# Start-up order on ScalarE and TensorE, and row-group placement of the dense-context operands of the first tower layer

A Trainium2 kernel in raw Bass, reviewed for correctness before it was run.

## The reference

~~~python
import numpy as np
import jax
import jax.numpy as jnp
def _softmax(x, axis=-1):
    return jax.nn.softmax(x, axis=axis)
def _gelu(x):
    return jax.nn.gelu(x, approximate=True)
def _silu(x):
    return jax.nn.silu(x)
def _sigmoid(x):
    return jax.nn.sigmoid(x)
def _layernorm(x, axis=-1, eps=1e-05):
    m = jnp.mean(x, axis=axis, keepdims=True)
    v = jnp.var(x, axis=axis, keepdims=True)
    return (x - m) / jnp.sqrt(v + eps)
def _scatter_add(tgt, idx, src, axis=0):
    return tgt.at[idx].add(src)
def _segment_sum(src, seg, n):
    return jax.ops.segment_sum(src, seg, n)
kernel_name = 'mk_dlrm_tower_d1_rec_r8_2d8ee4'
def setup_inputs(seed: int=0):
    np.random.seed(seed)
    _w = jnp.asarray
    def _rec_inputs():
        import jax
        import jax.numpy as jnp
        _tk = jax.random.key(seed)
        dense_ctx = jax.random.normal(jax.random.fold_in(_tk, 190), (2048, 16), jnp.float32)
        ids = jnp.stack([jax.random.randint(jax.random.fold_in(_tk, 200 + f), (2048,), 0, v, jnp.int32) for f, v in enumerate([12500, 1250, 1250, 125000, 1000, 1250, 12500, 1000, 12500, 125000, 1000, 12500, 1250, 1000, 125000, 1000])], axis=1)
        tbl_0 = 0.05 * jax.random.normal(jax.random.fold_in(_tk, 500 + 0), (12500, 16), jnp.float32)
        tbl_1 = 0.05 * jax.random.normal(jax.random.fold_in(_tk, 500 + 1), (1250, 16), jnp.float32)
        tbl_2 = 0.05 * jax.random.normal(jax.random.fold_in(_tk, 500 + 2), (1250, 16), jnp.float32)
        tbl_3 = 0.05 * jax.random.normal(jax.random.fold_in(_tk, 500 + 3), (125000, 16), jnp.float32)
        tbl_4 = 0.05 * jax.random.normal(jax.random.fold_in(_tk, 500 + 4), (1000, 16), jnp.float32)
        tbl_5 = 0.05 * jax.random.normal(jax.random.fold_in(_tk, 500 + 5), (1250, 16), jnp.float32)
        tbl_6 = 0.05 * jax.random.normal(jax.random.fold_in(_tk, 500 + 6), (12500, 16), jnp.float32)
        tbl_7 = 0.05 * jax.random.normal(jax.random.fold_in(_tk, 500 + 7), (1000, 16), jnp.float32)
        tbl_8 = 0.05 * jax.random.normal(jax.random.fold_in(_tk, 500 + 8), (12500, 16), jnp.float32)
        tbl_9 = 0.05 * jax.random.normal(jax.random.fold_in(_tk, 500 + 9), (125000, 16), jnp.float32)
        tbl_10 = 0.05 * jax.random.normal(jax.random.fold_in(_tk, 500 + 10), (1000, 16), jnp.float32)
        tbl_11 = 0.05 * jax.random.normal(jax.random.fold_in(_tk, 500 + 11), (12500, 16), jnp.float32)
        tbl_12 = 0.05 * jax.random.normal(jax.random.fold_in(_tk, 500 + 12), (1250, 16), jnp.float32)
        tbl_13 = 0.05 * jax.random.normal(jax.random.fold_in(_tk, 500 + 13), (1000, 16), jnp.float32)
        tbl_14 = 0.05 * jax.random.normal(jax.random.fold_in(_tk, 500 + 14), (125000, 16), jnp.float32)
        tbl_15 = 0.05 * jax.random.normal(jax.random.fold_in(_tk, 500 + 15), (1000, 16), jnp.float32)
        _rk = jax.random.fold_in(_tk, 7)
        r_x0 = -0.000233584 + 0.999828 * jax.random.normal(jax.random.fold_in(_rk, 101), (2048, 39, 16), jnp.float32)
        W_top1 = 0.0606339 * jax.random.normal(jax.random.fold_in(_tk, 801), (272, 512), jnp.float32)
        W_top2 = 0.0441942 * jax.random.normal(jax.random.fold_in(_tk, 802), (512, 256), jnp.float32)
        W_top3 = 0.0625 * jax.random.normal(jax.random.fold_in(_tk, 803), (256, 1), jnp.float32)
        b_top1 = jnp.zeros((512,), jnp.float32)
        b_top2 = jnp.zeros((256,), jnp.float32)
        return (dense_ctx, ids, tbl_0, tbl_1, tbl_2, tbl_3, tbl_4, tbl_5, tbl_6, tbl_7, tbl_8, tbl_9, tbl_10, tbl_11, tbl_12, tbl_13, tbl_14, tbl_15, r_x0, W_top1, b_top1, W_top2, b_top2, W_top3)
    dense_ctx, ids, tbl_0, tbl_1, tbl_2, tbl_3, tbl_4, tbl_5, tbl_6, tbl_7, tbl_8, tbl_9, tbl_10, tbl_11, tbl_12, tbl_13, tbl_14, tbl_15, r_x0, W_top1, b_top1, W_top2, b_top2, W_top3 = _rec_inputs()
    def _L0_rec_setup():
        import jax, jax.numpy as jnp
        import numpy as np
        B, S, F, D, K = (1024, 16, 39, 16, 16)
        key = jax.random.key(seed)
        k1, k2, k3, k4, k5 = jax.random.split(key, 5)
        xl = jax.random.normal(k1, (B, S, D), dtype=jnp.float32)
        x0 = jax.random.normal(k2, (B, F, D), dtype=jnp.float32)
        w = jnp.broadcast_to(jnp.eye(D, dtype=jnp.float32), (K, D, D)) + 0.02 * jax.random.normal(k3, (K, D, D), dtype=jnp.float32)
        alpha = jnp.ones((S * F, K), dtype=jnp.float32) + 0.02 * jax.random.normal(k4, (S * F, K), dtype=jnp.float32)
        hv = jnp.ones((K, D, 1), dtype=jnp.float32) + 0.02 * jax.random.normal(k5, (K, D, 1), dtype=jnp.float32)
        return {'xl': xl, 'x0': x0, 'w': w, 'alpha': alpha, 'hv': hv}
    _L0_rec_all = _L0_rec_setup()
    _L0_rec_in = {k: v for k, v in _L0_rec_all.items() if k in ('w', 'alpha', 'hv')}
    del _L0_rec_all
    return {'dense_ctx': dense_ctx, 'ids': ids, 'tbl_0': tbl_0, 'tbl_1': tbl_1, 'tbl_2': tbl_2, 'tbl_3': tbl_3, 'tbl_4': tbl_4, 'tbl_5': tbl_5, 'tbl_6': tbl_6, 'tbl_7': tbl_7, 'tbl_8': tbl_8, 'tbl_9': tbl_9, 'tbl_10': tbl_10, 'tbl_11': tbl_11, 'tbl_12': tbl_12, 'tbl_13': tbl_13, 'tbl_14': tbl_14, 'tbl_15': tbl_15, 'r_x0': r_x0, 'W_top1': W_top1, 'b_top1': b_top1, 'W_top2': W_top2, 'b_top2': b_top2, 'W_top3': W_top3, 'L0_rec_w': _L0_rec_in['w'], 'L0_rec_alpha': _L0_rec_in['alpha'], 'L0_rec_hv': _L0_rec_in['hv']}
def reference(dense_ctx, ids, tbl_0, tbl_1, tbl_2, tbl_3, tbl_4, tbl_5, tbl_6, tbl_7, tbl_8, tbl_9, tbl_10, tbl_11, tbl_12, tbl_13, tbl_14, tbl_15, r_x0, W_top1, b_top1, W_top2, b_top2, W_top3, L0_rec_w, L0_rec_alpha, L0_rec_hv):
    import jax
    import jax.numpy as jnp
    def _L0_rec_ref(xl, x0, w, alpha, hv):
        import jax, jax.numpy as jnp
        import numpy as np
        B, S, F, D, K = (1024, 16, 39, 16, 16)
        b, s, d = xl.shape
        f = x0.shape[1]
        A = jnp.repeat(x0, s, axis=1)
        Bm = jnp.repeat(xl, f, axis=2).reshape(b, s * f, d)
        out = jnp.einsum('bnh,bnd,nk,khd,kd->bkh', A, Bm, alpha, w, hv[..., 0])
        return out
    e = jnp.stack([tbl_0[ids[:, 0]], tbl_1[ids[:, 1]], tbl_2[ids[:, 2]], tbl_3[ids[:, 3]], tbl_4[ids[:, 4]], tbl_5[ids[:, 5]], tbl_6[ids[:, 6]], tbl_7[ids[:, 7]], tbl_8[ids[:, 8]], tbl_9[ids[:, 9]], tbl_10[ids[:, 10]], tbl_11[ids[:, 11]], tbl_12[ids[:, 12]], tbl_13[ids[:, 13]], tbl_14[ids[:, 14]], tbl_15[ids[:, 15]]], axis=1)
    z = _L0_rec_ref(e, r_x0, L0_rec_w, L0_rec_alpha, L0_rec_hv)
    z = z.reshape(z.shape[0], -1)
    h = jnp.concatenate([z, dense_ctx], axis=1)
    h = jnp.maximum(h @ W_top1 + b_top1, 0.0)
    h = jnp.maximum(h @ W_top2 + b_top2, 0.0)
    y = h @ W_top3
    return y
_drawn_inputs = setup_inputs
def setup_inputs(seed=0):
    import zlib
    import numpy as np
    out = dict(_drawn_inputs(seed))
    spreads = {'b_top1': (0.0, 0.1), 'b_top2': (0.0, 0.1)}
    factors = {}
    for name, (base, spread) in spreads.items():
        noise = np.random.default_rng([zlib.crc32(name.encode()), seed]).standard_normal(out[name].shape)
        drawn = base * np.exp(spread * noise) if base else spread * noise
        out[name] = jnp.asarray(drawn.astype(out[name].dtype))
    for name, factor in factors.items():
        out[name] = (out[name] * factor).astype(out[name].dtype)
    return out
~~~

## The kernel before

This version passed the check below.

Parts that the change does not touch are left out, as marked.

~~~python
from contextlib import ExitStack
import concourse.bass as bass
from concourse import mybir
B, F, S, D, K = 2048, 39, 16, 16, 16
P = 128
HB = 256
NH = B // HB
CH = 2 * HB
NCH = B // CH
UNITS = 2 * ((F + 7) // 8)
BT = CH // P
NT = B // P
FT = (F + 7) // 8
HP = D // 2
QH = HP // 2
CW = 8
ZW = 2 * K
H1, H2 = 512, 256
VOCAB = [12500, 1250, 1250, 125000, 1000, 1250, 12500, 1000, 12500, 125000, 1000, 12500, 1250, 1000, 125000, 1000]
TP = 125
HOT = [4, 1, 2, 5, 12, 7, 10, 13, 15]
N_FIRST = 4
N_LAST = 7
KT = {f: VOCAB[f] // TP for f in HOT}
KT_AT = {f: sum(KT[g] for g in HOT[:n]) for n, f in enumerate(HOT)}
KT_ALL = sum(KT.values())
PACKS = [HOT[:N_FIRST], HOT[N_FIRST:]]
TABLE_LOADS = [[(0, 112), (112, TP)], [(0, TP)]]
PACK_K = [sum(KT[f] for f in pack) for pack in PACKS]
SIZES = [(0, 1, 8), (1, 5, 10), (5, 9, 8)]
assert all(KT[f] == size for lo, hi, size in SIZES for f in HOT[lo:hi])
SIZE_OF = {f: n for n, (lo, hi, _) in enumerate(SIZES) for f in HOT[lo:hi]}
SUMS = [[1, 2, 4, 5], [7, 10, 13, 12, 15]]
SUM_RUNS = [[(0, 2, 2, 3)], [(0, 3, 1, 3), (3, 2, 1, 3)]]
LAST_RUNS = [SUM_RUNS[0], [(0, 2, 1, 3), (3, 1, 1, 1)]]
SUM_W = 5 * D
# ... lines 37 to 42 left out
UH = FT
UNIT_OF = [0, 1, 4, 2, 3]
FILL_OF = [0, 0, 1, 2, 2]
FILL_STEPS = [[0, 1], [2], [3, 4]]
FILL_BLOCKS = [[0, 1], [4], [2, 3]]
X_TILES = 3
STEP_TILE = [0, 0, 1, 2, 2]
LAST_STEP = [1, 2, 4]
TILE_LOADS = [1, 2, 1]
TILE_ROWS = [32, 16, 32]
TILE_AT = [0, 64, 32]
X_ROWS = sum(TILE_ROWS)
NX = 5
NPROD = 4
NPLANE = 9
Y_TILES, QT = 4, 32
GATHERED = [[[f for f in fs if f not in HOT[:end_hot(n)]] for fs in ([0, 1, 2, 3, 4, 5, 6], [13, 14, 15], [7, 8, 9, 10, 11, 12])] for n in range(NH)]
FILL_PACK = [max([p for p, pack in enumerate(PACKS[:2]) for f in pack if f < top]) for top in (7, 16, 16)]
# ... lines 61 to 69 left out
WINDOWS = _windows()
# ... lines 71 to 73 left out
EC = max(window_start(f) for f in range(8 * FT)) + CW
assert max(window_start(f) for f in range(16)) + CW <= 7 * D and min(window_start(f) for f in range(32, F)) >= 13 * D
AT_IDENT, AT_H_MASK, AT_K_MASK, AT_ROW = 0, P, 3 * P, 3 * P + K
N_CONSTS = AT_ROW + len(SIZES)
STEPS = UH * NH
BEFORE = -1
PLANES = {}
for _lo, _hi in [(0, N_FIRST), (N_FIRST, len(HOT))]:
    for _k in range(max(KT[f] for f in HOT[_lo:_hi])):
        PLANES.setdefault(BEFORE, []).append((0, *hot_with(_k, _lo, _hi), _k))
PLANES[0] = [PLANES[BEFORE].pop()]
KEEPS = {}
for _n in range(1, NH):
    _steps = range(1, 3) if _n == 1 else range(4, 7) if _n == 2 else range(7, 11) if _n == 3 else range(UH * (_n - 1) - 4, UH * (_n - 1) + 1)
    _most = max(KT.values())
    for _k in range(_most):
        PLANES.setdefault(_steps[_k * len(_steps) // _most], []).append((_n, *hot_with(_k, 0, end_hot(_n)), _k))
    KEEPS[_steps[-1] + (1 if _n == 1 else 2)] = _n
ALL_PLANES = [plane for s in sorted(PLANES) for plane in PLANES[s]]
PLANE_AT = {(n, lo, k): at for at, (n, lo, hi, k) in enumerate(ALL_PLANES)}
PLANES_BY = {n: max(at for at, plane in enumerate(ALL_PLANES) if plane[0] == n) + 1 for n in range(NH)}
FIRST_PLANES = sum(n == 0 and lo < N_FIRST for n, lo, hi, k in ALL_PLANES)
def kept_at(n, p):
    return p + 1 if n == 0 else n + 2
PE_IDS = 4
JOBS = {BEFORE: [("ids", n, j) for n in range(2) for j in range(0, len(HOT), 2)]}
for _n in range(2, PE_IDS):
    for _j in range(0, len(HOT), 2):
        JOBS.setdefault(2 * _n - 3 + _j // 5, []).append(("ids", _n, _j))
FIRST_JOBS = N_FIRST // 2
IDS_JOBS = (len(HOT) + 1) // 2
for _n in range(NH):
    for _t, _job in [(0, ("l1", _n, 0)), (1, ("l1", _n, 1)), (2, ("l2", _n, 0)), (4, ("l2", _n, 1)), (5, ("l3", _n, 0))]:
        JOBS.setdefault(min(UH * (_n + 1) + _t, STEPS), []).append(_job)
for _s in range(UH, STEPS + 1):
    JOBS.get(_s, []).sort(key=lambda job: job[1])
ALL_JOBS = [job for s in sorted(JOBS) for job in JOBS[s]]
JOB_AT = {job: n for n, job in enumerate(ALL_JOBS)}
def last_ids(n):
    return max(JOB_AT[job] for job in JOB_AT if job[:2] == ("ids", n))
IDLE_TURNS = {(0, 1): 4, (0, 2): 10, (1, 0): 10}
CONTRACTS = {2: [0, 1], 3: [2], 4: [3], 5: [4]}
# ... lines 116 to 118 left out
GATHERS_AFTER = [-1, 1, 2]
IDS_REL = {UH * (n - 1) - 7: n for n in range(PE_IDS, NH)}
def x0_loads(tile):
    return sum(TILE_LOADS[was % X_TILES] for was in range(tile % NX, tile + 1, NX))
CB = 8
CW1, CX = H1 // CB, B // CB
def program(nc, t):
    fp32, bf16, fp16, i32 = mybir.dt.float32, mybir.dt.bfloat16, mybir.dt.float16, mybir.dt.int32
    ALU, ACT = mybir.AluOpType, mybir.ActivationFunctionType
    AX = mybir.AxisListType
    ctx = ExitStack()
    with ctx:
        def sb(name, shape, dt):
            return ctx.enter_context(nc.sbuf_tensor(name, shape, dt))
        def sem(name):
            return ctx.enter_context(nc.semaphore(name))
        banks = [ctx.enter_context(nc.psum_tensor(f"bank{n}", [P, 512], fp32)) for n in range(8)]
# ... lines 136 to 158 left out
        e_cols = sb("e_cols", [P, 2, 2, UH * P], fp32)
        x0 = sb("x0", [P, NX, HP * HB], fp32)
        warm = sb("warm", [P, 2], fp32)
        prod = sb("prod", [P, NPROD, HP * HB], fp32)
        spare = prod[:].rearrange("p a c -> p (a c)")
        n_win = FT * D // 2 * P // 2
        at_win = 2 * HP * HB
        windows_c = spare[:, at_win:at_win + n_win].bitcast(bf16).rearrange("p (g d c) -> p g d c", g=FT, d=D // 2)
        assert at_win + n_win <= NPROD * HP * HB
        first_rest = [prod[0:TP, 1, n * PACK_K[0] * D:(n + 1) * PACK_K[0] * D].rearrange("p (k d) -> p k d", d=D) for n in range(2)]
        zeros = sb("zeros", [P, 512], bf16)
        neg_ident = sb("neg_ident", [TP, TP], bf16)
        tower = sb("tower", [P, 10 * HB], fp32)
        h1 = tower[:, 0:4 * HB].rearrange("p (a c) -> p a c", a=H1 // P)
        h2 = tower[:, 4 * HB:6 * HB].rearrange("p (a c) -> p a c", a=H2 // P)
        z_t = tower[:, 6 * HB:10 * HB].rearrange("p (n a c) -> p n a c", n=2, a=2)
        ids_hot = tower[0:len(HOT), 0:B].bitcast(i32)
        ab_t = tower[:, 0:2 * FT * P].rearrange("p (s m) -> p s m", s=2)
        ctx_x = sb("ctx_x", [32 + D, B], fp32)
        ctx_w = sb("ctx_w", [32 + D, H1], fp32)
        w1_z = sb("w1_z", [P, 2, H1], fp32)
        w2 = sb("w2", [P, H1 // P, H2], fp32)
        b_w3 = sb("b_w3", [P, (H1 + 2 * H2) // P], fp32)
        b1, b2, w3 = b_w3[:, 0:H1 // P], b_w3[:, H1 // P:(H1 + H2) // P], b_w3[:, (H1 + H2) // P:]
        w3_col = sb("w3_col", [P, H2 // P, QT], fp32)
        y_rows = sb("y_rows", [P, 2, HB // Y_TILES], fp32)
        in_ids = sem("in_ids")
        in_ids_0 = sem("in_ids_0")
        in_ids_hot = sem("in_ids_hot")
        in_row = sem("in_row")
        in_id8 = sem("in_id8")
        ids_stored = sem("ids_stored")
        in_ids_b = {n: sem(f"in_ids_b_{n}") for n in range(PE_IDS, NH)}
        ids_rel = sem("ids_rel")
        w3_cleared = sem("w3_cleared")
        w3_set = sem("w3_set")
        pick_made = sem("pick_made")
        in_h4 = sem("in_h4")
# ... lines 197 to 213 left out
        alpha_rest = sem("alpha_rest")
        table_split = sem("table_split")
        neg_made = sem("neg_made")
        table_rest = sem("table_rest")
        first_left = sem("first_left")
        zeros_set = sem("zeros_set")
        ab_summed = sem("ab_summed")
        alpha_cleared = sem("alpha_cleared")
        ab_t_kept = sem("ab_t_kept")
        m_summed = sem("m_summed")
        m_kept = sem("m_kept")
        hot_made = sem("hot_made")
        hot_used = sem("hot_used")
        rows_kept = sem("rows_kept")
        e_spread = sem("e_spread")
        win_turned = sem("win_turned")
        prod_made = sem("prod_made")
        z_summed = sem("z_summed")
        z_kept = sem("z_kept")
        t_filled = sem("t_filled")
        t_emptied = sem("t_emptied")
        N_TOWER_LOADS, N_CTX_LOADS = 2, 4
        block = ctx.enter_context(nc.Block())
        ab_bank = [win_bank[1], win_bank[1], win_bank[2], win_bank[2], win_bank[2]]
        M_SUMS = [([4], win_bank[1]), ([0, 1], z_bank), ([2, 3], win_bank[2])]
        ab_at, in_bank = [0, P, 0, P, 2 * P], [2, 2, 5, 5, 5]
        _first_k = KT[HOT[N_FIRST]]
        TABLES_LEFT = [(slice(KT_AT[HOT[N_FIRST]], KT_AT[HOT[N_FIRST]] + _first_k), o_bank[1][0:TP, 0:_first_k * D].rearrange("p (k d) -> p k d", d=D)),
                       (slice(KT_AT[HOT[N_FIRST + 1]], KT_ALL), z_bank[0:TP, 0:(PACK_K[1] - _first_k) * D].rearrange("p (k d) -> p k d", d=D))]
        def fill_at(n, j):
            return 3 * n + j
        ids_rows = t["ids_half"].rearrange("s b -> (s b)")[0:len(HOT) * B].rearrange("(n f b) -> n f b", n=NH, b=HB)
        @block.sync
        def _(sp):
            def load_x0(tile):
                n, j = divmod(tile, X_TILES)
                row = n * X_ROWS + TILE_AT[j]
                if tile >= NX:
                    was_n, was_j = divmod(tile - NX, X_TILES)
                    sp.wait_ge(prod_made, was_n * UH + LAST_STEP[was_j] + 1)
                loads = TILE_LOADS[j]
                for i in range(loads):
                    sp.dma_start(x0[i:P:loads, tile % NX, :], t["x0"][row:row + TILE_ROWS[j], :].unsqueeze(1).to_broadcast(
                        [TILE_ROWS[j], P // (TILE_ROWS[j] * loads), HP * HB])).then_inc(in_x0[tile % NX], 16)
            def load_table(p):
                for f in PACKS[p]:
                    rows = t[f"tbl_{f}"].rearrange("(r k) d -> r (k d)", r=TP)
                    for lo, hi in TABLE_LOADS[p]:
                        sp.dma_start(table[lo:hi, KT_AT[f]:KT_AT[f] + KT[f], :].rearrange("r k d -> r (k d)"), rows[lo:hi, :]
                                     ).then_inc(in_table[p], 16)
            def load_ids(n):
                sp.wait_ge(hot_made, PLANES_BY[n - 2])
                sp.dma_start(ids_b[:, n % 2, :, :].rearrange("p f b -> p (f b)"), ids_rows[n].rearrange("f b -> (f b)").unsqueeze(0)
                             .to_broadcast([P, len(HOT) * HB])).then_inc(in_ids_b[n], 16)
            def load_ctx():
                rows = t["w1_ctx"].rearrange("(r a) c -> r a c", a=CB)
                for at in (0, 32):
                    sp.dma_start(ctx_x[at:at + D, :].rearrange("r (a c) -> r a c", a=CB), rows[:, :, CW1:]).then_inc(in_ctx, 16)
                    sp.dma_start(ctx_w[at:at + D, :].rearrange("r (a c) -> r a c", a=CB), rows[:, :, 0:CW1]).then_inc(in_ctx, 16)
            def store_y(n):
                sp.wait_ge(t_emptied, JOB_AT["l3", n, 0] + 1)
                sp.dma_start(t["out"][n].rearrange("(q b) -> q b", q=Y_TILES), y_rows[0:P:QT, n % 2, :]).then_inc(y_stored[n % 2], 16)
            ids = t["ids"].rearrange("(t p) f -> p t f", p=P)
            sp.dma_start(ids_all[:, 0:2, :], ids[:, 0:2, :]).then_inc(in_ids_0, 16)
            load_table(0)
            sp.dma_start(consts[:], t["consts"]).then_inc(in_consts, 16)
            sp.dma_start(w_hv[:], t["w_hv"].rearrange("(a p) h -> p a h", p=P)).then_inc(in_w_hv, 16)
            load_table(1)
            load_x0(0)
            sp.dma_start(ids_all[:, 2:, :], ids[:, 2:, :]).then_inc(in_ids, 16)
            sp.dma_start(h4_mask[:], t["consts"][0:P:2, AT_H_MASK:AT_H_MASK + 2].unsqueeze(0).to_broadcast([2, P // 2, 2])).then_inc(in_h4, 16)
            sp.wait_ge(gathered[0][0], 16 * 2 * len(GATHERED[0][0]))
            load_x0(1)
            sp.wait_ge(gathered[0][1], 16 * 2 * len(GATHERED[0][1]))
            load_x0(2)
# ... lines 289 to 308 left out
            for n in range(2):
                sp.wait_ge(y_stored[n], 16 * NH // 2)
        @block.gpsimd
        def _(pool):
            pool.wait_ge(in_ids_0, 16)
            for n in range(NH):
                if n == 1:
                    pool.wait_ge(in_ids, 16)
                for j in range(3):
                    if UH * (n - 1) + GATHERS_AFTER[j] > 0:
                        pool.wait_ge(prod_made, UH * (n - 1) + GATHERS_AFTER[j])
                    for f in GATHERED[n][j]:
                        for tile in range(2 * n, 2 * n + 2):
# ... lines 322 to 324 left out
                            ).then_inc(gathered[n][j], 16)
        @block.vector
        def _(dve):
            def make_plane(n, lo, hi, k):
                if k == 0 and n == 0 and lo == 0:
                    dve.wait_ge(t_emptied, FIRST_JOBS)
                elif k == 0 and n < PE_IDS:
                    dve.wait_ge(t_emptied, last_ids(n) + 1)
                elif k == 0:
                    dve.wait_ge(ids_rel, n - PE_IDS + 1)
                at = PLANE_AT[n, lo, k]
                if at >= NPLANE:
                    dve.wait_ge(hot_used, at - NPLANE + 1)
                nc.vector.tensor_scalar(onehot[:, at % NPLANE, lo:hi, :], ids_b[0:TP, n % 2, lo:hi, :],
                                        float(k), None, ALU.is_equal).then_inc(hot_made, 1)
            def keep_rows(n, packs):
                dve.wait_ge(hot_used, FIRST_PLANES if (n, packs) == (0, [0]) else PLANES_BY[n])
                for p in packs:
                    for first, places, fields, apart in (SUM_RUNS if n < NH - 1 else LAST_RUNS)[p]:
# ... lines 344 to 347 left out
            def split_off(n):
                ks = slice(0, PACK_K[0])
                dve.wait_ge(table_split, n + 1)
                nc.vector.tensor_tensor(first_rest[n], table[:, ks, :] if n == 0 else first_rest[0], parts[:, ks, n, :],
                                        ALU.subtract).then_inc(first_left, 1)
# ... lines 353 to 364 left out
            for n in range(3):
# ... lines 366 to 369 left out
                if n < 2:
                    dve.wait_ge(alpha_split, n + 1)
                    nc.vector.tensor_tensor(alpha_r[:, n, :, :], src, alpha_p[:, :, n, K:2 * K], ALU.subtract).then_inc(alpha_rest, 1)
            for n, plane in enumerate(PLANES[BEFORE][:FIRST_PLANES]):
                make_plane(*plane)
                if n in (1, 3):
# ... lines 376 to 390 left out
            def multiply(s):
# ... lines 392 to 398 left out
                elif s == 1:
                    dve.wait_ge(table_split, 3)
                elif s > 1:
                    dve.wait_ge(ab_summed, FT - 3 + s)
                at = FILL_STEPS[j].index(g) * HB
                nc.vector.tensor_tensor(
                    prod[:, s % NPROD, :].rearrange("p (q b) -> p q b", q=HP), x0[:, tile % NX, :].rearrange("p (q b) -> p q b", q=HP),
                    win_bank[j][:, at:at + HB].unsqueeze(1).to_broadcast([P, HP, HB]), ALU.mult).then_inc(prod_made, 1)
            for s in range(STEPS):
                multiply(s)
                if s in KEEPS:
                    keep_rows(KEEPS[s], [0, 1])
                if s == 1:
                    keep_rows(0, [1])
                for plane in PLANES.get(s, []):
                    make_plane(*plane)
                if s == 4:
                    dve.wait_ge(in_b_w3, 16)
                    dve.wait_ge(w3_cleared, 1)
                    nc.vector.tensor_copy(w3_col[:, :, 0:1], w3.unsqueeze(2)).then_inc(w3_set, 1)
        @block.scalar
        def _(act):
            def empty(job):
                kind, n, m = job
                src = t_bank[JOB_AT[job] % 2]
                act.wait_ge(t_filled, JOB_AT[job] + 1)
                if kind == "ids":
                    if n >= 2 and m == 0:
                        act.wait_ge(hot_made, PLANES_BY[n - 2])
                    hi = min(m + 2, len(HOT))
                    for row, (first, end, _) in enumerate(SIZES):
# ... lines 430 to 434 left out
                elif kind == "l1":
                    for i in range(2):
                        block = m + 2 * i
                        made = nc.scalar.activation(h1[:, block, :], src[:, i * HB:(i + 1) * HB], ACT.Relu, bias=b1[:, block:block + 1])
                elif kind == "l2":
                    made = nc.scalar.activation(h2[:, m, :], src[:, 0:HB], ACT.Relu, bias=b2[:, m:m + 1])
                else:
                    if n >= 2:
                        act.wait_ge(y_stored[n % 2], 16 * (n // 2))
                    made = nc.scalar.copy(y_rows[:, n % 2, :], src[:, 0:HB // Y_TILES])
                made.then_inc(t_emptied, 1)
            def spread_e(n, j):
                act.wait_ge(rows_kept, kept_at(n, FILL_PACK[j]))
                for i in range(j + 1):
                    act.wait_ge(gathered[n][i], 16 * 2 * len(GATHERED[n][i]))
                if n >= 2:
                    act.wait_ge(win_turned, fill_at(n - 2, j) + 1)
                if n == 0 and j == 1:
                    act.wait_ge(padded, 1)
                for ft in FILL_BLOCKS[j]:
                    base, inner = WINDOWS[ft]
# ... lines 456 to 461 left out
            def take_row_off(n):
                act.wait_ge(in_ids_b[n], 16)
                for row, (lo, hi, _) in enumerate(SIZES):
                    if lo < end_hot(n):
# ... lines 466 to 468 left out
            def keep_ab(ft):
                act.wait_ge(ab_summed, in_bank[ft])
                if ft == 0:
                    act.wait_ge(ids_cast, 2)
                src = ab_bank[ft][:, ab_at[ft]:ab_at[ft] + P].rearrange("p (s m c) -> p s m c", s=2, c=CW)
                for a in range(2):
                    made = nc.scalar.copy(ab_t[:, :, ft * P:(ft + 1) * P].rearrange("p s (m h c) -> p s m h c", h=2, c=CW)[:, a],
                                          src[:, a].unsqueeze(2).to_broadcast([P, 8, 2, CW]))
                made.then_inc(ab_t_kept, 1)
            def keep_part(p, n):
                ks = slice(KT_AT[PACKS[p][0]], KT_AT[PACKS[p][0]] + PACK_K[p])
                if n == 0:
                    act.wait_ge(in_table[p], 16 * len(TABLE_LOADS[p]) * len(PACKS[p]))
                else:
                    act.wait_ge([first_left, table_rest][p], n)
                for ks, left in [(ks, table[:, ks, :])] if n == 0 else [(ks, first_rest[n - 1])] if p == 0 else TABLES_LEFT:
                    made = nc.scalar.copy(parts[:, ks, n, :], left)
                made.then_inc(table_split, 1)
            def keep_z(n):
                act.wait_ge(z_summed, UH * (n + 1))
                nc.scalar.copy(z_t[:, n % 2, :, :].rearrange("p a c -> p (a c)"), z_bank[:]).then_inc(z_kept, 1)
            def cut_m(n, mask):
                units, bank = M_SUMS[n]
                act.wait_ge(m_summed, n + 1)
                for h in range(2):
                    made = nc.scalar.activation(
                        m_w[:, units[0]:units[-1] + 1, :].rearrange("p u (a h) -> p (u a) h", h=2)[:, :, h],
                        bank[:, 0:len(units) * 2 * P].rearrange("p (a h) -> p a h", h=2)[:, :, h], ACT.Copy, scale=mask[:, h:h + 1])
                made.then_inc(m_kept, 1)
            act.dma_start(ids_hot, t["ids_t"][0:len(HOT), :]).then_inc(in_ids_hot, 16)
            act.dma_start(id8[:], t["consts"][0:len(HOT), 0:len(HOT)]).then_inc(in_id8, 16)
            act.dma_start(row_of[:], t["consts"][:, AT_ROW:AT_ROW + len(SIZES)]).then_inc(in_row, 16)
            act.dma_start(alpha[:], t["alpha"].rearrange("(g p) k -> p g k", p=P)).then_inc(in_alpha, 16)
            act.wait_ge(warm_set, 1)
            nc.scalar.activation(warm[:, 1:2], warm[:, 0:1], ACT.Identity)
            act.dma_start(windows_c[:, 0:2], t["windows_c"][:, 0:2].bitcast(bf16)).then_inc(in_win[0], 16)
            act.dma_start(windows_c[:, 2:], t["windows_c"][:, 2:].bitcast(bf16)).then_inc(in_win[1], 16)
            act.wait_ge(in_row, 16)
            for job in JOBS[BEFORE][:FIRST_JOBS]:
                empty(job)
            keep_part(0, 0)
            for job in JOBS[BEFORE][FIRST_JOBS:IDS_JOBS - 1]:
                empty(job)
            keep_part(0, 1)
            empty(JOBS[BEFORE][IDS_JOBS - 1])
            act.wait_ge(in_w_hv, 16)
            for a in range(2):
                made = nc.scalar.activation(v_dk[:, a, :], w_hv[:, a, 0:D], ACT.Copy, scale=w_hv[:, a, D:D + 1])
            made.then_inc(v_made, 1)
            keep_part(0, 2)
            for ft in range(FT):
                keep_ab(ft)
            keep_part(1, 0)
            spread_e(0, 0)
            keep_part(1, 1)
            act.wait_ge(in_consts, 16)
            act.wait_ge(in_h4, 16)
            cut_m(0, h8_mask)
            empty(JOBS[BEFORE][IDS_JOBS])
            keep_part(1, 2)
            cut_m(1, h4_mask[:])
            for job in JOBS[BEFORE][IDS_JOBS + 1:IDS_JOBS + 3]:
                empty(job)
            cut_m(2, h4_mask[:])
            for job in JOBS[BEFORE][IDS_JOBS + 3:]:
                empty(job)
            for s in range(STEPS):
                n, g = divmod(s, UH)
                jobs = JOBS.get(s, [])
                if g == 0 and n > 1:
                    empty(jobs[0])
                    jobs = jobs[1:]
                if g == 0 and n > 0:
                    keep_z(n - 1)
                if g in (0, 1):
                    spread_e(n, g + 1)
                elif g == 3 and n + 1 < NH:
                    spread_e(n + 1, 0)
                if s == UH:
                    act.wait_ge(in_b_w3, 16)
                for job in jobs:
                    empty(job)
                if s in IDS_REL:
                    take_row_off(IDS_REL[s])
            empty(JOBS[STEPS][0])
            keep_z(NH - 1)
            for job in JOBS[STEPS][1:]:
                empty(job)
        @block.tensor
        def _(pe):
            def fill_t(job):
                kind, n, m = job
                at = JOB_AT[job]
                out = t_bank[at % 2]
                if at >= 2:
                    pe.wait_ge(t_emptied, at if kind == "l1" and m == 0 else at - 1)
                if kind == "ids":
                    pe.wait_ge(ids_cast, 1 if n == 0 else 2)
                    for f in range(m, min(m + 2, len(HOT))):
                        made = nc.tensor.matmul(out[0:TP, (f - m) * HB:(f - m + 1) * HB], pick[:, f:f + 1].to_broadcast([len(HOT), TP]),
                                                ids_half[:, n * HB:(n + 1) * HB], start=True, stop=True)
                elif kind == "l1":
                    if m == 0:
                        for block in range(H1 // P):
                            rows = slice(32 * (block % 2), 32 * (block % 2) + D)
                            nc.tensor.matmul(t_bank[(at + block) % 2][:, block // 2 * HB:(block // 2 + 1) * HB],
                                             ctx_w[rows, block * P:(block + 1) * P], ctx_x[rows, n * HB:(n + 1) * HB],
                                             start=block < 2, stop=False, skip_group_check=True)
                        pe.wait_ge(z_kept, n + 1)
                    for i in range(2):
                        w = slice((m + 2 * i) * P, (m + 2 * i + 1) * P)
                        for a in range(2):
                            made = nc.tensor.matmul(out[:, i * HB:(i + 1) * HB], w1_z[:, a, w], z_t[:, n % 2, a, :],
                                                    start=False, stop=a == 1, skip_group_check=True)
                elif kind == "l2":
                    for k in (0, 2, 1, 3):
                        if m == 0:
                            pe.wait_ge(t_emptied, JOB_AT["l1", n, k % 2] + 1)
                        made = nc.tensor.matmul(out[:, 0:HB], w2[:, k, m * P:(m + 1) * P], h1[:, k, :], start=k == 0, stop=k == 3)
                else:
                    yw = HB // Y_TILES
                    if n == 0:
                        pe.wait_ge(w3_set, 1)
                    for k in range(H2 // P):
                        pe.wait_ge(t_emptied, JOB_AT["l2", n, k] + 1)
                        for q in range(Y_TILES):
                            made = nc.tensor.matmul(out[q * QT:(q + 1) * QT, 0:yw], w3_col[:, k, :], h2[:, k, q * yw:(q + 1) * yw],
                                                    start=k == 0, stop=k == H2 // P - 1)
                made.then_inc(t_filled, 1)
            def pick_rows(n, lo, hi, k):
                pe.wait_ge(hot_made, PLANE_AT[n, lo, k] + 1)
                if k == 0 and n > 0:
                    pe.wait_ge(rows_kept, kept_at(n - 1, 1))
                for j in range(lo, hi):
                    f = HOT[j]
                    p = 0 if f in SUMS[0] else 1
                    at = SUMS[p].index(f)
                    for bt in range(2):
                        out = o_bank[p][:, bt * 3 * SUM_W:(bt + 1) * 3 * SUM_W].rearrange("p (s f d) -> p s f d", s=3, d=D)[:, :, at, :]
                        made = nc.tensor.matmul(out, onehot[:, PLANE_AT[n, lo, k] % NPLANE, j, bt * P:(bt + 1) * P],
                                                parts[:, KT_AT[f] + k, :, :],
                                                start=k == 0 and bt == 0 and f == next(g for g in HOT[lo:hi] if g in SUMS[p]), stop=k == KT[f] - 1, skip_group_check=True)
                made.then_inc(hot_used, 1)
            def rest_sums(n):
                if n == 0:
                    pe.wait_ge(in_table[1], 16 * len(TABLE_LOADS[1]) * len(PACKS[1]))
                    pe.wait_ge(neg_made, 1)
                    for ks, left in TABLES_LEFT:
                        nc.tensor.matmul(left, ident[0:TP, 0:TP], table[:, ks, :], start=True, stop=False, skip_group_check=True)
                pe.wait_ge(table_split, 3 + n + 1)
                for ks, left in TABLES_LEFT:
                    made = nc.tensor.matmul(left, neg_ident[:], parts[:, ks, n, :], start=False, stop=True, skip_group_check=True)
                made.then_inc(table_rest, 1)
            def turn_windows(n, j):
                if n == 0 and j > 0:
                    pe.wait_ge(m_kept, 1 if j == 1 else 3)
                if n > 0:
                    pe.wait_ge(prod_made, UH * (n - 1) + FILL_STEPS[j][-1] + 1)
                for _ in range(IDLE_TURNS.get((n, j), 0)):
                    nc.tensor.transpose(win_bank[j][:, 0:P], ident, ident)
                pe.wait_ge(e_spread, fill_at(n, j) + 1)
                at = FILL_BLOCKS[j][0] * P
                for i in range(len(FILL_STEPS[j])):
                    for bt in range(2):
                        if len(FILL_STEPS[j]) == 2:
                            src = e_cols[:, n % 2, bt, at + i:at + 2 * P:2]
                        else:
                            src = e_cols[:, n % 2, bt, at:at + P]
                        made = nc.tensor.transpose(win_bank[j][:, i * HB + bt * P:i * HB + (bt + 1) * P], src, ident)
                made.then_inc(win_turned, 1)
            def contract(s):
                n, g = divmod(s, UH)
                if g == 0 and n > 0:
                    pe.wait_ge(z_kept, n)
                if n == 0 and g in (0, 3):
                    pe.wait_ge(m_kept, 2 if g == 0 else 3)
                pe.wait_ge(prod_made, s + 1)
                for hp in range(HP):
                    a, q = divmod(hp, QH)
# ... lines 648 to 658 left out
                                start=part == 0 and odd == 0 and ab_at[ft] == 0, stop=part == 2 and odd == 1, skip_group_check=True)
                made.then_inc(ab_summed, 1)
            def sum_m(n):
                units, bank = M_SUMS[n]
                for i, g in enumerate(units):
                    for a in range(2):
                        if g < 4:
                            w = ab_t[:, a, g // 2 * 2 * P + g % 2:(g // 2 + 1) * 2 * P:2]
                        else:
                            w = ab_t[:, a, 4 * P:]
                        made = nc.tensor.matmul(bank[:, i * 2 * P:(i + 1) * 2 * P], w, v_diag[:, a, :], start=a == 0, stop=a == 1)
                made.then_inc(m_summed, 1)
            pe.wait_ge(zeros_set, 1)
            for _ in range(6):
                nc.tensor.matmul(win_bank[0][:], zeros[:, 0:P], zeros[:], start=True, stop=True)
            pe.wait_ge(pick_made, 1)
            for job in JOBS[BEFORE][:IDS_JOBS]:
                fill_t(job)
            pe.wait_ge(alpha_split, 3)
            pe.wait_ge(in_win[0], 16)
            sum_ab(0)
            sum_ab(1)
            pe.wait_ge(in_win[1], 16)
            for ft in range(2, FT):
                sum_ab(ft)
            pe.wait_ge(table_split, 3)
            for plane in PLANES[BEFORE][:FIRST_PLANES]:
                pick_rows(*plane)
            pe.wait_ge(in_consts, 16)
            rest_sums(0)
            pe.wait_ge(v_spread, 1)
            pe.wait_ge(ab_t_kept, FT)
            sum_m(0)
            turn_windows(0, 0)
            rest_sums(1)
            fill_t(JOBS[BEFORE][IDS_JOBS])
            pe.wait_ge(table_split, 6)
            for plane in PLANES[BEFORE][FIRST_PLANES:]:
                pick_rows(*plane)
            sum_m(1)
            for job in JOBS[BEFORE][IDS_JOBS + 1:IDS_JOBS + 3]:
                fill_t(job)
            sum_m(2)
            for plane in PLANES[0]:
                pick_rows(*plane)
            for job in JOBS[BEFORE][IDS_JOBS + 3:]:
                fill_t(job)
            for s in range(STEPS):
                n, g = divmod(s, UH)
                if s == 2:
                    for unit in CONTRACTS[2]:
                        contract(unit)
                    for plane in PLANES[1]:
                        pick_rows(*plane)
                if s == 4:
                    for unit in CONTRACTS[4]:
                        contract(unit)
                if s == 1 or g == 2:
                    turn_windows(n, g)
                elif g == 4 and n + 1 < NH:
                    turn_windows(n + 1, 0)
                planes = PLANES.get(s - 1, []) if s > 2 else []
                units = CONTRACTS.get(s, []) if s not in (0, 2, 4) else []
                if s == UH * (NH - 1):
                    contract(units[0])
                    units = units[1:]
                for job in JOBS.get(s, []):
                    if job[0] == "l3":
                        fill_t(job)
                for unit in units:
                    contract(unit)
                if g in (1, 3):
                    for plane in planes:
                        pick_rows(*plane)
                if s == UH:
                    pe.wait_ge(in_ctx, 16 * N_CTX_LOADS)
                    pe.wait_ge(in_tower, 16 * N_TOWER_LOADS)
                for job in JOBS.get(s, []):
                    if job[0] != "l3":
                        fill_t(job)
                if g == 0 and n > 0:
                    turn_windows(n, 1)
                if g not in (1, 3):
                    for plane in planes:
                        pick_rows(*plane)
            contract(CONTRACTS[STEPS][0])
            fill_t(JOBS[STEPS][0])
            contract(CONTRACTS[STEPS][1])
            for job in JOBS[STEPS][1:]:
                fill_t(job)
def _constants():
# ... lines 750 to 761 left out
def kernel(**inputs):
# ... lines 763 to 771 left out
    arrays.update({
# ... lines 773 to 775 left out
        "w_hv": np.concatenate([a["L0_rec_w"].transpose(2, 0, 1), a["L0_rec_hv"].transpose(1, 0, 2)], axis=2)
                .reshape(D // 2, 2, K, D + 1).transpose(1, 0, 2, 3).reshape(D * K, D + 1),
        "w1_z": w1[0:K * D].reshape(K, HP, 2, H1).transpose(1, 0, 2, 3).reshape(K * D, H1),
        "w1_ctx": np.concatenate([w1[K * D:].reshape(P, CW1), a["dense_ctx"].T.reshape(P, CX)], axis=1), "w2": a["W_top2"],
        "b_w3": np.concatenate([a["b_top1"].reshape(H1 // P, P), a["b_top2"].reshape(H2 // P, P),
                                a["W_top3"].reshape(H2 // P, P)]).T,
    })
    arrays = {f"{name}_dram": np.ascontiguousarray(value) for name, value in arrays.items()}
    nc = bacc.Bacc("TRN2", target_bir_lowering=False, num_devices=1)
    t = {name.removesuffix("_dram"): nc.dram_tensor(name, value.shape, mybir.dt.from_np(value.dtype), kind="ExternalInput").ap()
         for name, value in arrays.items()}
    t["ids_half"] = nc.dram_tensor("ids_half_dram", (S, B), mybir.dt.float16).ap()
    t["w1_ctx_parts"] = nc.dram_tensor("w1_ctx_parts_dram", (3, D, CB, CW1 + CX), mybir.dt.bfloat16).ap()
    out = nc.dram_tensor("out_dram", (B, 1), mybir.dt.float32, kind="ExternalOutput").ap()
# ... lines 790 to 793 left out
~~~

## The change

The change shortens the path to the first product. ScalarE empties all first-half id jobs before splitting tables and spreads the first windows before keeping the alpha sums. TensorE picks the first hot rows before the alpha sums and turns the first windows before the table remainders. The dense-context activations and weights are also loaded at partitions 0, 32, 64 and 96, so that the four K=16 matmuls of the first tower layer occupy four row groups of the array instead of two.

~~~diff
--- before.py
+++ after.py
@@ -173,10 +173,10 @@
         h2 = tower[:, 4 * HB:6 * HB].rearrange("p (a c) -> p a c", a=H2 // P)
         z_t = tower[:, 6 * HB:10 * HB].rearrange("p (n a c) -> p n a c", n=2, a=2)
         ids_hot = tower[0:len(HOT), 0:B].bitcast(i32)
         ab_t = tower[:, 0:2 * FT * P].rearrange("p (s m) -> p s m", s=2)
-        ctx_x = sb("ctx_x", [32 + D, B], fp32)
-        ctx_w = sb("ctx_w", [32 + D, H1], fp32)
+        ctx_x = sb("ctx_x", [3 * 32 + D, B], fp32)
+        ctx_w = sb("ctx_w", [3 * 32 + D, H1], fp32)
         w1_z = sb("w1_z", [P, 2, H1], fp32)
         w2 = sb("w2", [P, H1 // P, H2], fp32)
         b_w3 = sb("b_w3", [P, (H1 + 2 * H2) // P], fp32)
         b1, b2, w3 = b_w3[:, 0:H1 // P], b_w3[:, H1 // P:(H1 + H2) // P], b_w3[:, (H1 + H2) // P:]
@@ -231,9 +231,9 @@
         z_summed = sem("z_summed")
         z_kept = sem("z_kept")
         t_filled = sem("t_filled")
         t_emptied = sem("t_emptied")
-        N_TOWER_LOADS, N_CTX_LOADS = 2, 4
+        N_TOWER_LOADS, N_CTX_LOADS = 2, 8
         block = ctx.enter_context(nc.Block())
         ab_bank = [win_bank[1], win_bank[1], win_bank[2], win_bank[2], win_bank[2]]
         M_SUMS = [([4], win_bank[1]), ([0, 1], z_bank), ([2, 3], win_bank[2])]
         ab_at, in_bank = [0, P, 0, P, 2 * P], [2, 2, 5, 5, 5]
@@ -266,9 +266,9 @@
                 sp.dma_start(ids_b[:, n % 2, :, :].rearrange("p f b -> p (f b)"), ids_rows[n].rearrange("f b -> (f b)").unsqueeze(0)
                              .to_broadcast([P, len(HOT) * HB])).then_inc(in_ids_b[n], 16)
             def load_ctx():
                 rows = t["w1_ctx"].rearrange("(r a) c -> r a c", a=CB)
-                for at in (0, 32):
+                for at in range(0, P, 32):
                     sp.dma_start(ctx_x[at:at + D, :].rearrange("r (a c) -> r a c", a=CB), rows[:, :, CW1:]).then_inc(in_ctx, 16)
                     sp.dma_start(ctx_w[at:at + D, :].rearrange("r (a c) -> r a c", a=CB), rows[:, :, 0:CW1]).then_inc(in_ctx, 16)
             def store_y(n):
                 sp.wait_ge(t_emptied, JOB_AT["l3", n, 0] + 1)
@@ -500,27 +500,24 @@
             act.dma_start(row_of[:], t["consts"][:, AT_ROW:AT_ROW + len(SIZES)]).then_inc(in_row, 16)
             act.dma_start(alpha[:], t["alpha"].rearrange("(g p) k -> p g k", p=P)).then_inc(in_alpha, 16)
             act.wait_ge(warm_set, 1)
             nc.scalar.activation(warm[:, 1:2], warm[:, 0:1], ACT.Identity)
+            act.wait_ge(in_row, 16)
+            for job in JOBS[BEFORE][:IDS_JOBS]:
+                empty(job)
+            keep_part(0, 0)
             act.dma_start(windows_c[:, 0:2], t["windows_c"][:, 0:2].bitcast(bf16)).then_inc(in_win[0], 16)
             act.dma_start(windows_c[:, 2:], t["windows_c"][:, 2:].bitcast(bf16)).then_inc(in_win[1], 16)
-            act.wait_ge(in_row, 16)
-            for job in JOBS[BEFORE][:FIRST_JOBS]:
-                empty(job)
-            keep_part(0, 0)
-            for job in JOBS[BEFORE][FIRST_JOBS:IDS_JOBS - 1]:
-                empty(job)
             keep_part(0, 1)
-            empty(JOBS[BEFORE][IDS_JOBS - 1])
             act.wait_ge(in_w_hv, 16)
             for a in range(2):
                 made = nc.scalar.activation(v_dk[:, a, :], w_hv[:, a, 0:D], ACT.Copy, scale=w_hv[:, a, D:D + 1])
             made.then_inc(v_made, 1)
             keep_part(0, 2)
+            spread_e(0, 0)
             for ft in range(FT):
                 keep_ab(ft)
             keep_part(1, 0)
-            spread_e(0, 0)
             keep_part(1, 1)
             act.wait_ge(in_consts, 16)
             act.wait_ge(in_h4, 16)
             cut_m(0, h8_mask)
@@ -569,9 +566,9 @@
                                                 ids_half[:, n * HB:(n + 1) * HB], start=True, stop=True)
                 elif kind == "l1":
                     if m == 0:
                         for block in range(H1 // P):
-                            rows = slice(32 * (block % 2), 32 * (block % 2) + D)
+                            rows = slice(32 * block, 32 * block + D)
                             nc.tensor.matmul(t_bank[(at + block) % 2][:, block // 2 * HB:(block // 2 + 1) * HB],
                                              ctx_w[rows, block * P:(block + 1) * P], ctx_x[rows, n * HB:(n + 1) * HB],
                                              start=block < 2, stop=False, skip_group_check=True)
                         pe.wait_ge(z_kept, n + 1)
@@ -673,35 +670,35 @@
                 nc.tensor.matmul(win_bank[0][:], zeros[:, 0:P], zeros[:], start=True, stop=True)
             pe.wait_ge(pick_made, 1)
             for job in JOBS[BEFORE][:IDS_JOBS]:
                 fill_t(job)
+            pe.wait_ge(table_split, 3)
+            for plane in PLANES[BEFORE][:FIRST_PLANES]:
+                pick_rows(*plane)
             pe.wait_ge(alpha_split, 3)
             pe.wait_ge(in_win[0], 16)
             sum_ab(0)
             sum_ab(1)
             pe.wait_ge(in_win[1], 16)
             for ft in range(2, FT):
                 sum_ab(ft)
-            pe.wait_ge(table_split, 3)
-            for plane in PLANES[BEFORE][:FIRST_PLANES]:
-                pick_rows(*plane)
             pe.wait_ge(in_consts, 16)
+            turn_windows(0, 0)
             rest_sums(0)
             pe.wait_ge(v_spread, 1)
             pe.wait_ge(ab_t_kept, FT)
             sum_m(0)
-            turn_windows(0, 0)
             rest_sums(1)
             fill_t(JOBS[BEFORE][IDS_JOBS])
             pe.wait_ge(table_split, 6)
             for plane in PLANES[BEFORE][FIRST_PLANES:]:
                 pick_rows(*plane)
+            for plane in PLANES[0]:
+                pick_rows(*plane)
             sum_m(1)
             for job in JOBS[BEFORE][IDS_JOBS + 1:IDS_JOBS + 3]:
                 fill_t(job)
             sum_m(2)
-            for plane in PLANES[0]:
-                pick_rows(*plane)
             for job in JOBS[BEFORE][IDS_JOBS + 3:]:
                 fill_t(job)
             for s in range(STEPS):
                 n, g = divmod(s, UH)
~~~

## The check

The check is the build for the chip, then a run in the instruction-level simulator with its race detector on. The run must end, and the outputs must be finite and agree with the reference within bounds. The ways it can end:

A. it passes
B. a data race: two accesses to the same memory (SBUF, PSUM or DRAM) that nothing orders, a PSUM bank conflict among them
C. a semaphore race: a wait that different increments can meet, or an increment or clear that is not ordered with a wait and can change what the wait sees
D. deadlock or hang: instructions wait on each other for ever, whether the build finds the cycle, the simulator stops, or the run times out
E. NaN or inf turns up in an output or on the way
F. wrong values: finite, but they differ from the reference by more than the check allows
G. a read of memory that was never written or still holds another tile's data, or an access out of bounds
H. the build refuses the kernel: no space, an operand or instruction that the hardware rules do not allow, or a check of the builder such as low-precision accumulation
I. the chip stops the program with an error

## The review, before the run

**Context operands (least trusted)**
- `ctx_x` and `ctx_w` now span 112 partitions. The last copy fills 96..111, so it is in bounds. SBUF bytes per partition do not change.
- `load_ctx` issues 4 × 2 = 8 DMAs, giving `in_ctx` 128. The only visible wait is `16 * N_CTX_LOADS` = 128, so every copy has landed.
- `slice(32 * block, 32 * block + D)` gives both operands the same start: 0, 32, 64 or 96. The Trainium skill's "TensorE: Matmul & The Clock Gate" lists 96 as a legal row tile.
- Banks are the doubt. Outputs go to `t_bank[(at + block) % 2]`.
  - Before, blocks 0 and 2 shared both a bank and row group 0; blocks 1 and 3 shared the other bank and row group 32.
  - Now row groups 0 and 64 write one bank, and 32 and 96 write the other, with no wait between them.
  - The skill's "PSUM — Partial Sum Buffer" says different row tiles must not write one bank × quadrant at the same time and reports a collision error on silicon.
  - Columns are disjoint (0:256 and 256:512) and matmuls start and finish in program order. Only a check that models row-tile concurrency would object.
- Written-bits: `start=block < 2` clears each bank once, and blocks 2 and 3 then overwrite clear columns. The K=128 matmuls accumulate afterwards. Values are unchanged.

**Deadlock, start-up chain**
- ScalarE's five empties need only `fill_t` jobs 0..4, and each fill at `at >= 2` waits for `at - 1` empties. No table is involved.
- `pick_rows` on the first planes needs `table_split` 3. `keep_part(0, 2)` needs `first_left` 2, which `split_off` supplies around planes 1 and 3. Plane 9 is the first to wait on `hot_used`, so there is no cycle.
- `spread_e(0, 0)` needs `rows_kept` 1, which needs `hot_used` 10. The ten first picks now precede `sum_ab`, and ScalarE reaches `spread_e` without needing `ab_summed`.
- `turn_windows(0, 0)` needs `e_spread` 1, which now precedes `keep_ab`. `rest_sums(0)` then needs `table_split` 4; the alpha sums it sits behind are already done.
- `PLANES[0]` is plane 19. VectorE makes it after `multiply(0)`, which needs the windows already turned, and after `hot_used` 11, which the pick of plane 10 supplies. Moving its pick ahead of `sum_m(1)` closes no loop.
- `cut_m(1)` waits for that later `sum_m(1)`. `keep_part(1, 2)` precedes it on ScalarE, so `table_split` 6 is not blocked.

**Reuse of memory**
- `windows_c` covers `prod` columns 4096..6655, in slots 2 and 3. Its DMA is only later. `multiply(2)` and `multiply(3)` wait for `ab_summed` 4 and 5, matching four blocks in slot 2 and one in slot 3.
- `first_rest` is in slot 1, and `multiply(1)` waits for `table_split` 3. The shown code places no other view in slot 0, so an earlier `multiply(0)` is safe.
- `ab_t` overlays `ids_hot`; `keep_ab(0)` still waits for `ids_cast` 2.
- `win_bank[0]`: warm-up, then the turn, both on TensorE. VectorE reads after `win_turned`.
- `win_bank[1]` and `win_bank[2]`: `sum_m` waits for `ab_t_kept` = 5.
- `o_bank[1]` and `z_bank`: the table remainders are read out before `table_split` 6, which precedes the second picks and `sum_m(1)`.
- `o_bank[0]`: the second planes touch only `SUMS[1]`, so `keep_rows(0, [0])` is undisturbed.

**Semaphore order**
- `hot_used`, `table_split`, `t_filled`, `m_summed`, `m_kept` and `win_turned` advance in the same sequence as before.

**Numerics**
- Same operands and dtypes; each output column still sums the same terms.

The dependency chains close. What remains is whether the detector treats two row groups writing one bank as concurrent.

A 0.56, B 0.27, C 0.02, D 0.05, E 0.01, F 0.02, G 0.01, H 0.04, I 0.02

Forecast: A

## The result

The version failed with a data race.

~~~text
PsumBankConflict: PSUM bank conflict (core 0): PE WRITE(bank6) and the earlier PE WRITE(bank6) both use PSUM bank 6, partitions 0-31, and nothing orders them: the earlier instruction is PE instruction #577 and engine PE is only synchronized with PE instructions through #568. PSUM collision: two Tensor Engine matmuls from different row tiles (stationary operands at SBUF partitions 0 and 64, tiling mode 32x128) write the same PSUM bank quadrant (partitions 0-127 and 0-127) without ordering. The PE array runs different row tiles of one tiling mode concurrently; on trn2 this is NRT error 1004 (PSUM_COLLISION) at 4 or more fp32 columns per matmul and silently wrong sums at 1-2 columns. Order the two with a semaphore wait, or put them on different banks. (neuron-cc's scheduler fences such pairs, in a pass concourse does not run; Tile serializes the accesses to each PSUM bank.)
Prior Instruction I-2034 :  PE Matmult wait:S[t_emptied]>=20 out=[dt.float32@bank6_set:[[512, 128], [1, 256]]] in=[dt.float32@ctx_x_set:[[2048, 16], [1, 256]], dt.float32@ctx_w_set:[[512, 16], [1, 128]]] start_tensor_calc=True stop_tensor_calc=False tile_size=(32, 128) tile_position=(0, 0) 
Current Instruction I-2036 :  PE Matmult out=[dt.float32@bank6_set+256:[[512, 128], [1, 256]]] in=[dt.float32@ctx_x_set+131072:[[2048, 16], [1, 256]], dt.float32@ctx_w_set+33024:[[512, 16], [1, 128]]] start_tensor_calc=False stop_tensor_calc=False tile_size=(32, 128) tile_position=(64, 0) 
~~~

## The repair

A later version passed the same check. Against the failing version:

~~~diff
--- before.py
+++ after.py
@@ -168,20 +168,20 @@
         first_rest = [prod[0:TP, 1, n * PACK_K[0] * D:(n + 1) * PACK_K[0] * D].rearrange("p (k d) -> p k d", d=D) for n in range(2)]
         zeros = sb("zeros", [P, 512], bf16)
         neg_ident = sb("neg_ident", [TP, TP], bf16)
         tower = sb("tower", [P, 10 * HB], fp32)
         h1 = tower[:, 0:4 * HB].rearrange("p (a c) -> p a c", a=H1 // P)
         h2 = tower[:, 4 * HB:6 * HB].rearrange("p (a c) -> p a c", a=H2 // P)
         z_t = tower[:, 6 * HB:10 * HB].rearrange("p (n a c) -> p n a c", n=2, a=2)
         ids_hot = tower[0:len(HOT), 0:B].bitcast(i32)
         ab_t = tower[:, 0:2 * FT * P].rearrange("p (s m) -> p s m", s=2)
-        ctx_x = sb("ctx_x", [3 * 32 + D, B], fp32)
-        ctx_w = sb("ctx_w", [3 * 32 + D, H1], fp32)
+        ctx_x = sb("ctx_x", [32 + D, B], fp32)
+        ctx_w = sb("ctx_w", [32 + D, H1], fp32)
         w1_z = sb("w1_z", [P, 2, H1], fp32)
         w2 = sb("w2", [P, H1 // P, H2], fp32)
         b_w3 = sb("b_w3", [P, (H1 + 2 * H2) // P], fp32)
         b1, b2, w3 = b_w3[:, 0:H1 // P], b_w3[:, H1 // P:(H1 + H2) // P], b_w3[:, (H1 + H2) // P:]
         w3_col = sb("w3_col", [P, H2 // P, QT], fp32)
         y_rows = sb("y_rows", [P, 2, HB // Y_TILES], fp32)
         in_ids = sem("in_ids")
         in_ids_0 = sem("in_ids_0")
         in_ids_hot = sem("in_ids_hot")
@@ -226,19 +226,19 @@
         hot_used = sem("hot_used")
         rows_kept = sem("rows_kept")
         e_spread = sem("e_spread")
         win_turned = sem("win_turned")
         prod_made = sem("prod_made")
         z_summed = sem("z_summed")
         z_kept = sem("z_kept")
         t_filled = sem("t_filled")
         t_emptied = sem("t_emptied")
-        N_TOWER_LOADS, N_CTX_LOADS = 2, 8
+        N_TOWER_LOADS, N_CTX_LOADS = 2, 4
         block = ctx.enter_context(nc.Block())
         ab_bank = [win_bank[1], win_bank[1], win_bank[2], win_bank[2], win_bank[2]]
         M_SUMS = [([4], win_bank[1]), ([0, 1], z_bank), ([2, 3], win_bank[2])]
         ab_at, in_bank = [0, P, 0, P, 2 * P], [2, 2, 5, 5, 5]
         _first_k = KT[HOT[N_FIRST]]
         TABLES_LEFT = [(slice(KT_AT[HOT[N_FIRST]], KT_AT[HOT[N_FIRST]] + _first_k), o_bank[1][0:TP, 0:_first_k * D].rearrange("p (k d) -> p k d", d=D)),
                        (slice(KT_AT[HOT[N_FIRST + 1]], KT_ALL), z_bank[0:TP, 0:(PACK_K[1] - _first_k) * D].rearrange("p (k d) -> p k d", d=D))]
         def fill_at(n, j):
             return 3 * n + j
@@ -261,19 +261,19 @@
                     for lo, hi in TABLE_LOADS[p]:
                         sp.dma_start(table[lo:hi, KT_AT[f]:KT_AT[f] + KT[f], :].rearrange("r k d -> r (k d)"), rows[lo:hi, :]
                                      ).then_inc(in_table[p], 16)
             def load_ids(n):
                 sp.wait_ge(hot_made, PLANES_BY[n - 2])
                 sp.dma_start(ids_b[:, n % 2, :, :].rearrange("p f b -> p (f b)"), ids_rows[n].rearrange("f b -> (f b)").unsqueeze(0)
                              .to_broadcast([P, len(HOT) * HB])).then_inc(in_ids_b[n], 16)
             def load_ctx():
                 rows = t["w1_ctx"].rearrange("(r a) c -> r a c", a=CB)
-                for at in range(0, P, 32):
+                for at in (0, 32):
                     sp.dma_start(ctx_x[at:at + D, :].rearrange("r (a c) -> r a c", a=CB), rows[:, :, CW1:]).then_inc(in_ctx, 16)
                     sp.dma_start(ctx_w[at:at + D, :].rearrange("r (a c) -> r a c", a=CB), rows[:, :, 0:CW1]).then_inc(in_ctx, 16)
             def store_y(n):
                 sp.wait_ge(t_emptied, JOB_AT["l3", n, 0] + 1)
                 sp.dma_start(t["out"][n].rearrange("(q b) -> q b", q=Y_TILES), y_rows[0:P:QT, n % 2, :]).then_inc(y_stored[n % 2], 16)
             ids = t["ids"].rearrange("(t p) f -> p t f", p=P)
             sp.dma_start(ids_all[:, 0:2, :], ids[:, 0:2, :]).then_inc(in_ids_0, 16)
             load_table(0)
             sp.dma_start(consts[:], t["consts"]).then_inc(in_consts, 16)
@@ -561,19 +561,19 @@
                     pe.wait_ge(t_emptied, at if kind == "l1" and m == 0 else at - 1)
                 if kind == "ids":
                     pe.wait_ge(ids_cast, 1 if n == 0 else 2)
                     for f in range(m, min(m + 2, len(HOT))):
                         made = nc.tensor.matmul(out[0:TP, (f - m) * HB:(f - m + 1) * HB], pick[:, f:f + 1].to_broadcast([len(HOT), TP]),
                                                 ids_half[:, n * HB:(n + 1) * HB], start=True, stop=True)
                 elif kind == "l1":
                     if m == 0:
                         for block in range(H1 // P):
-                            rows = slice(32 * block, 32 * block + D)
+                            rows = slice(32 * (block % 2), 32 * (block % 2) + D)
                             nc.tensor.matmul(t_bank[(at + block) % 2][:, block // 2 * HB:(block // 2 + 1) * HB],
                                              ctx_w[rows, block * P:(block + 1) * P], ctx_x[rows, n * HB:(n + 1) * HB],
                                              start=block < 2, stop=False, skip_group_check=True)
                         pe.wait_ge(z_kept, n + 1)
                     for i in range(2):
                         w = slice((m + 2 * i) * P, (m + 2 * i + 1) * P)
                         for a in range(2):
                             made = nc.tensor.matmul(out[:, i * HB:(i + 1) * HB], w1_z[:, a, w], z_t[:, n % 2, a, :],
                                                     start=False, stop=a == 1, skip_group_check=True)
~~~

## Which parts matter

Each of these was run through the same check:

- only the part of the repair at lines 177 to 178 (from `ctx_x = sb("ctx_x", [3 * 32 + D, B], fp32)`) of the failing version: was refused by the build ("IndexError: slice (Some(64), Some(80), None) for dimension 0 is out of range [0, 48] for [48, 2048] /   line 788, in kernel: program(nc, t) /   line 246, in program: @block.sync")
- only the part of the repair at lines 235 to 235 (from `N_TOWER_LOADS, N_CTX_LOADS = 2, 8`) of the failing version: failed with a semaphore race ("SemaphoreRace: PE (I-2033) waits for semaphore $124 in_ctx >= 64, which can be met by SP (I-80) (incremented it to 16), SP (I-81) (incremented it to 32), SP (I-82) (incremented it to 48), SP (I-83) (incremented it to 64) and also by SP (I-84) (incremented it to 80), SP (I-85) (incremented it to 96), SP (I-86) (incremented it to 112), SP (I-87) (incremented it to 128): on hardware the wait may pass after either.")
- only the part of the repair at lines 270 to 270 (from `for at in range(0, P, 32):`) of the failing version: deadlocked ("DeadlockException: Deadlock detected! / simulate(): machine quiescent with 8 timeline(s) still parked — deadlock: /   core 0 I-102: parked on SemWait { wait: SyncWait { sync_type: semaphore, id: 173, ant_name: Some("hot_made"), wait_mode: sem_ge_imm, wait_value: Some(40), wait_reg: None }, receive_overhead_ns: 0 }")
- only the part of the repair at lines 570 to 570 (from `rows = slice(32 * block, 32 * block + D)`) of the failing version: passed the check

## Why

**The fault.** The changed line is `rows = slice(32 * block, 32 * block + D)`. It sits in the loop that writes the dense-context part of the first tower layer. The output of that loop goes to `t_bank[(at + block) % 2]`, so blocks 0 and 2 share one bank and blocks 1 and 3 share the other. Before the change, the operands used `32 * (block % 2)`. Blocks 0 and 2 then also shared row tile 0, and blocks 1 and 3 shared row tile 32. After it, each bank takes two different row tiles: 0 and 64 in one, 32 and 96 in the other.

**The message, counted out.**
- The prior instruction waits for `t_emptied` >= 20. For an "l1" job with `m == 0` the wait value is `at`, so `at` is 20. Ten ids jobs are in `JOBS[BEFORE]`. Ten more, for `_n` 2 and 3, fall in steps 1 to 4. Job 20 is therefore ("l1", 0, 0) at step 5, the first trip.
- Block 0 writes `t_bank[20 % 2]` at column 0 from partition 0. This is I-2034, with `start_tensor_calc=True` and `tile_position=(0, 0)`.
- Block 2 writes `t_bank[22 % 2]`, the same bank, at column 256. Its `ctx_x` offset is 131072 = 64 × 2048. Its `ctx_w` offset is 33024 = 64 × 512 + 256. This is I-2036 at `tile_position=(64, 0)`.

Both write partitions 0-127 of bank 6. No wait stands between blocks in the loop, and `pe.wait_ge(z_kept, n + 1)` comes only after it. The tool says PE is synchronized with its own instructions only through #568, while the earlier write is #577. Program order on one engine does not order two row tiles that the array runs concurrently. Disjoint columns do not help, because the conflict is per bank quadrant. Blocks 1 and 3 have the same form, but the run stopped at the first pair.

**The repair.** The part at line 570 alone passed, so restoring `32 * (block % 2)` is sufficient. It is a cure: each bank again receives one row tile in each run of this loop, so the concurrent pair no longer exists. Blocks 0 and 1 still use different row tiles, in different banks.

The other three parts only remove copies that are then unread, and none of them passed when applied alone.
- Narrowing `ctx_x` and `ctx_w` alone is refused, because the load loop still slices rows 64 to 80 of a 48-row tensor.
- Setting `N_CTX_LOADS` to 4 alone makes a wait for 64 while eight loads raise `in_ctx` to 128, hence the semaphore race.
- Loading only at 0 and 32 alone gives `in_ctx` at most 4 × 16 = 64. In PE's code the wait for 16 × 8 = 128 stands at `s == UH`, ahead of that step's "l1" fills, so PE can never pass it. This is a missing count rather than a cycle. The printed parked instruction waits for `hot_made` >= 40, which equals `PLANES_BY[2]`. The chain from PE's stop to that wait is inferred, not shown.

The reordered start-up on ScalarE and TensorE is untouched by the repair and remains in a version that passed, so it has nothing to do with the failure.

**Not settled.** Whether four row tiles could be kept, with a semaphore wait between the two writers of a bank or with four banks, was not run.

## On a chip

Yes, harm is to be expected. The Trainium skill's "PSUM — Partial Sum Buffer" records that two TensorE writes from different row tiles of one tiling mode into one bank × quadrant raise error 1004 at 4 or more fp32 columns, and these matmuls write 256; the tool message says the same. This version itself was not run on a chip.

## The review in hindsight

The review named the cause exactly but chose A, with B at 0.27. It had the two row groups, the shared bank, the missing wait and the rule that forbids the pair.

The step that went wrong is "Columns are disjoint (0:256 and 256:512) and matmuls start and finish in program order. Only a check that models row-tile concurrency would object." The first half does not answer the rule the review had just cited, which is about bank × quadrant and not columns. Starting and finishing in order also does not keep two row tiles from writing at the same time. The second half is true as written; the forecast then held it more likely than not, without grounds, that a detector covering PSUM bank conflicts would leave this one out.

The earlier code held a further sign. `block % 2` chose the row group and `(at + block) % 2` chose the bank, so within one job the passing version gave each bank one row group. The change broke that pairing on one side only.

The review's conclusion on deadlock and start-up held: the new order survives in the version that passed.

## What to carry to other kernels

When matmuls with a small contraction are spread over more row tiles, list the (row tile, tiling mode, bank, quadrant) of each and look for two different row tiles of one tiling mode in one bank quadrant with no semaphore wait or explicit drain that orders them. Program order on TensorE and disjoint columns do not order such a pair. If the number of row tiles grows, check whether two of them now write one bank quadrant, and which wait orders those writes. When loads are added or removed, check the tensor shape, the load loop, the rows read and the awaited count against each other: three of the partial runs here gave a build error, a semaphore race and a deadlock.
